# A change to a kernel

A Trainium2 kernel in raw Bass. Each change is traced through the code before it is run; then its result is given, and at the end why.

## The inputs

The reference program's inputs, by name, type and shape:

~~~text
x: float32 [3125, 256]
src: int32 [50000]
dst: int32 [50000]
edge_weight: float32 [50000]
edge_weight_n2: float32 [50000]
L0_gnn_W1: float32 [4, 64, 256]
L0_gnn_a1: float32 [4, 128]
L0_gnn_W2: float32 [256, 256]
L0_gnn_a2: float32 [512]
L1_gnn_gamma: float32 [256]
L1_gnn_beta: float32 [256]
L1_gnn_W_in: float32 [256, 256]
L1_gnn_b_in: float32 [256]
L1_gnn_W_out: float32 [256, 256]
L1_gnn_b_out: float32 [256]
L1_gnn_W_x2i: float32 [512, 512]
L1_gnn_b_x2i: float32 [512]
L1_gnn_W_h2h: float32 [256, 512]
~~~

## The kernel

This version passes the check below. Parts that the changes do not touch are left out, as marked.

~~~python
import concourse.bass as bass
from concourse import mybir
from contextlib import ExitStack, contextmanager
F32, I32, BF16, U32 = mybir.dt.float32, mybir.dt.int32, mybir.dt.bfloat16, mybir.dt.uint32
ALU, ACT, AX = mybir.AluOpType, mybir.ActivationFunctionType, mybir.AxisListType
N, D, E = 3125, 256, 50000
HEADS, HID = 4, 64
TN = 125
NT = N // TN
CH = 128
SH = 14
EC = 392
EP = EC * CH
IQ, IP = 4, 104
NI = IQ * IP
G = 8
NG = NI // G
RB = 16
RING = 8
# ... lines 20 to 25 left out
class Chain:
    def __init__(self, eng, sem):
        self.eng, self.sem, self.done, self.here, self.turn, self.per = eng, sem, 0, 0, None, 0
    def step(self, ins):
        ins.then_inc(self.sem, 1)
        self.here += 1
    def wait(self, back=0):
        n = self.done + self.here - back
        self.eng.wait_ge(self.sem, n if self.turn is None else self.turn * self.per + n)
# ... lines 35 to 44 left out
        self.turn, self.done, self.here = None, self.done + turns * per, 0
class Flow:
    def __init__(self, hbuf, res, s_tr, s_h, s_zc, s_w):
        self.hbuf, self.res, self.s_tr, self.s_h, self.s_zc, self.s_w = hbuf, res, s_tr, s_h, s_zc, s_w
@contextmanager
def turns_of(eng, turns, chain=None, per=0):
# ... lines 51 to 53 left out
    else:
        with chain.loop(turns, per) as i:
            yield i
def alternate(eng, count, step, chain=None, per=0):
    with turns_of(eng, count // 2, chain, 2 * per) as i:
        step(i * 2, 0, i)
# ... lines 60 to 76 stand in the diff
    ctx = ExitStack()
    with ctx:
        held = []
        def sem(name):
            held.append(nc.alloc_semaphore(name=name))
            return held[-1]
        def end_stage():
            with nc.Block() as block:
                @block.gpsimd
                def _(pool):
                    nc.clear_and_free_semaphores(held)
            held.clear()
        def fence(block, name, engines=("sync", "scalar", "tensor", "vector")):
            s_here = sem(name)
            for which in engines:
                def program(eng):
                    eng.drain().then_inc(s_here, 1)
                    eng.wait_ge(s_here, len(engines))
                {"sync": block.sync, "scalar": block.scalar, "tensor": block.tensor,
                 "vector": block.vector, "gpsimd": block.gpsimd}[which](program)
        def sb(name, shape, dt=F32, scope=ctx):
            return scope.enter_context(nc.sbuf_tensor(name, shape, dt))
        def dram(name, shape, dt=F32):
            return nc.dram_tensor(name, shape, dt, kind="Internal").ap()
        rec_half = dram("rec_half", (EP, 4))
        rec_src = dram("rec_src", (EP, 4))
# ... lines 103 to 108 left out
        fin_tab, fout_tab = dram("fin_tab", (N, D)), dram("fout_tab", (N, D))
        bank = [ctx.enter_context(nc.psum_tensor(f"bank{i}", [128, 512], F32)) for i in range(8)]
# ... lines 111 to 113 left out
        ident = sb("ident", [128, 128])
        below = sb("below", [128, 128])
        ones = sb("ones", [128, 128])
        eps = sb("eps", [128, 1])
        KD = D // 128
        x_sb = sb("x_sb", [TN, NT, D])
        x_flat = x_sb[:].rearrange("p t d -> p (t d)")
        acc = sb("acc", [TN, NT * (D + HEADS)])
        w_aug = [sb(f"w_aug{i}", [128, KD, D + 2 * HEADS]) for i in range(2)]
        cnt_s = sb("cnt_s", [128, NT])
        cnt_d = sb("cnt_d", [128, NT])
        place_i = sb("place_i", [128, EC], I32)
        rec_s = sb("rec_s", [128, EC, 4])
# ... lines 127 to 131 left out
                    "weight": sb(name + "_weight", [128, NI]), "tiles": sb(name + "_tiles", [1, NI], I32)}
        it_s, it_d = item_arrays("src"), item_arrays("dst")
# ... lines 134 to 145 left out
        w_all = sb("w_all", [128, NI * HEADS])
        def scatter(name, pool, rec, to, first, last, ready=None):
# ... lines 148 to 185 left out
        def rank(name, tmp):
            digit, equal, run, place, tot, cnt, incl, off = tmp
            s_tot, s_sum, s_turn = sem(name + "_tot"), sem(name + "_sum"), sem(name + "_turn")
            def vector(dve, c, rec, low, buckets):
# ... lines 190 to 202 left out
                def count(b, i):
                    c.step(v.tensor_tensor_scan(run[:, i, :], equal[:, i, :], equal[:, i, :], off[:, bass.ds(b, 1)], ALU.add, ALU.bypass))
                def take(i):
                    c.step(v.copy_predicated(place[:], equal[:, i, :].bitcast(U32), run[:, i, :]))
# ... lines 207 to 234 left out
        with ExitStack() as scope:
# ... lines 236 to 251 left out
            s_iota, s_const, s_x, s_pad, s_in, s_c = (sem(k) for k in ("iota", "const", "in_x", "pad", "in_edges", "order_c"))
# ... lines 253 to 288 left out
                def _(pool):
                    for t, pattern, per in ((part, [[0, 1]], 1), (col, [[1, 128]], 0), (item_no, [[1, IQ]], IQ)):
                        nc.gpsimd.iota(t[:], pattern, base=0, channel_multiplier=per,
                                       allow_small_or_imprecise_dtypes=True).then_inc(s_iota, 1)
# ... lines 293 to 350 left out
                def _(act):
                    act.wait_ge(s_wt, 2)
                    for i, heads in enumerate((HEADS, 1)):
                        for k in range(KD):
                            nc.scalar.activation(w_aug[i][:, k, 0:D], bank[2 + 3 * i + k][:, 0:D], ACT.Copy)
                            nc.scalar.activation(w_aug[i][:, k, D:D + 2 * heads], bank[4 + 3 * i][:, k * 2 * heads:(k + 1) * 2 * heads], ACT.Copy)
# ... lines 357 to 376 left out
                def _(pe):
                    flag = pe.value_load(disorder[0:1, 0:1], min_val=0, max_val=1)
                    with pe.If(flag != 0):
                        for i in range(2):
                            passes[i][1](pe, TN if i == 0 else NT)
                @block.gpsimd
                def _(pool):
                    flag = pool.value_load(disorder[0:1, 0:1], min_val=0, max_val=1)
                    with pool.If(flag != 0):
                        for i in range(2):
                            pool.wait_ge(s_pl, i + 1)
                            scatter(f"sort{i}", pool, rec_u, rec_dst if i else rec_half, 0, EC // (2 * SH))
                            pool.sem_inc(s_sc, 1)
                @block.sync
                def _(sp):
                    flag = sp.value_load(disorder[0:1, 0:1], min_val=0, max_val=1)
                    with sp.If(flag != 0):
                        sp.wait_ge(s_sc, 1)
                        sp.dma_start(rec_u[:], rec_half.rearrange("(p j) f -> p j f", p=128)).then_inc(s_re, 16)
                        sp.wait_ge(s_re, 16)
            end_stage()
        def items(block, scope, name, which, recs, counts, it, attention):
            t25 = [sb(f"{name}_b{i}", [128, NT], F32, scope) for i in range(8)]
            start, end, sc, ec, n, ib, dl, tmp = t25
# ... lines 401 to 406 left out
            rows = sb(name + "_rows", [IP, IQ, CH * 4], F32, scope)
# ... lines 408 to 416 left out
            s_c, s_j, s_rows, s_t, s_tl, s_rw, s_tr, s_ed, s_b = (sem(name + k) for k in (
# ... lines 418 to 421 left out
            def _(dve):
# ... lines 423 to 461 left out
                if attention:
                    k2 = rows[:].rearrange("p q (s f) -> p (q s) f", f=4)[:, :, 0]
                    L = IQ * CH
# ... lines 465 to 485 left out
            def _(pool):
                pool.wait_ge(s_j, 1)
                for q in range(IQ):
                    nc.gpsimd.indirect_dma_start(rows[:, q, :], None, recs.rearrange("(c s) f -> c (s f)", s=CH),
                                                 bass.IndirectOffsetOnAxis(ap=jcol_i[:, q:q + 1], axis=0)).then_inc(s_rows, 16)
# ... lines 491 to 509 left out
            def _(pe):
                pe.wait_ge(s_rw, 1)
                for b, t in enumerate((loc, oth, wg, hi)):
                    for q in range(IQ):
                        nc.tensor.transpose(bank[b][:, q * IP:(q + 1) * IP], t[:, q, :], ident[0:IP, 0:IP])
                pe.drain().then_inc(s_tr, 1)
        def row_stats(block, name):
            s_c, s_v, s_q = sem(name + "_c"), sem(name + "_v"), sem(name + "_q")
# ... lines 518 to 535 left out
            def _(act):
                act.wait_ge(s_v, 1)
                nc.scalar.activation(rstd[:], rstd[:], ACT.Sqrt, bias=eps[0:TN, :]).then_inc(s_q, 1)
        def project(block, scope, name, srcs, weights, bias, width, func, finish, store, prepare=None, act_ahead=None):
            K = KD * srcs
            s_h, s_tr, s_ht, s_z, s_zc, s_c = (sem(name + k) for k in ("_h", "_tr", "_ht", "_z", "_zc", "_c"))
            s_w = [sem(name + f"_w{b}") for b in range(2)]
            hbuf = sb(name + "_hbuf", [TN, 2, K * 128], F32, scope)
            h_t = sb(name + "_h_t", [128, 2, K, TN], F32, scope)
            res = sb(name + "_res", [TN, 2, width], F32, scope)
            nb = (K + 3) // 4
            flow = Flow(hbuf=hbuf, res=res, s_tr=s_tr, s_h=s_h, s_zc=s_zc, s_w=s_w)
            def product(b):
                return bank[4 + b][0:TN, 0:width]
            @block.vector
            def _(dve):
                dve.sem_inc(s_h, 2)
                prepare(dve, Chain(dve, s_c), flow)
            @block.tensor
            def _(pe):
                pe.sem_inc(s_tr, 2)
                pe.sem_inc(s_z, 2)
                def ahead(n, b, r):
                    pe.wait_ge(s_h, n + 3)
                    pe.wait_ge(s_ht, n + 1)
                    for k in range(K):
                        last = nc.tensor.transpose(bank[2 * b + k // 4][:, (k % 4) * TN:(k % 4 + 1) * TN],
                                                   hbuf[:, b, k * 128:(k + 1) * 128], ident[0:TN, 0:TN])
                    last.then_inc(s_tr, 1)
                def behind(n, b, r):
                    pe.wait_ge(s_ht, n + 3)
                    pe.wait_ge(s_zc, n + 1)
                    for k in range(K):
# ... lines 569 to 575 stand in the diff
            def _(act):
                act.sem_inc(s_ht, 2)
                act.sem_inc(s_zc, 2)
                if act_ahead is not None:
                    act_ahead(act, 0, 0)
                def ahead(n, b, r):
                    if act_ahead is not None:
                        act_ahead(act, n + 1, 1 - b)
                    act.wait_ge(s_tr, n + 3)
                    act.wait_ge(s_z, n + 1)
                    for k in range(nb):
                        m = min(4, K - 4 * k)
                        last = nc.scalar.activation(h_t[:, b, 4 * k:4 * k + m, :],
                                                    bank[2 * b + k][:, 0:m * TN].rearrange("p (k n) -> p k n", k=m), func)
                    last.then_inc(s_ht, 1)
                def behind(n, b, r):
                    act.wait_ge(s_z, n + 3)
                    act.wait_ge(s_w[b], r * 16 + 16)
                    finish(act, n, product(b), res[:, b, :]).then_inc(s_zc, 1)
                skewed(act, NT, ahead, behind)
            @block.sync
            def _(sp):
                for b in range(2):
                    sp.sem_inc(s_w[b], 16)
                alternate(sp, NT, lambda n, b, r: store(sp, n, b, flow))
                for b in range(2):
                    sp.wait_ge(s_w[b], 16 + 16 * ((NT + 1 - b) // 2))
# ... lines 603 to 609 left out
        def table_store(table):
            def store(sp, n, b, flow):
                sp.wait_ge(flow.s_zc, n + 3)
                sp.dma_start(table[bass.ds(n * TN, TN), :], flow.res[:, b, 0:D]).then_inc(flow.s_w[b], 16)
            return store
        def split_tables(block, name, heads):
            s_c = sem(name)
# ... lines 617 to 626 left out
        def edge_softmax(block, scope, name, H):
            s_lo, s_l, s_sum, s_c = (sem(name + k) for k in ("_sel", "_look", "_sum", "_c"))
# ... lines 629 to 634 left out
            prod = sb(name + "_prod", [128, G, H, NT], F32, scope)
# ... lines 636 to 643 left out
            def _(sp):
                sp.sem_inc(s_lo, 2)
                def step(n, b, r):
                    sp.wait_ge(s_lo, n + 1)
                    sp.dma_start(rows_l[:, b, :], rows_of(row_local, n)).then_inc(s_r[b], 16)
                    sp.dma_start(rows_o[:, b, :], rows_of(row_other, n)).then_inc(s_r[b], 16)
                alternate(sp, NG, step)
# ... lines 651 to 679 left out
            def _(pe):
                pe.sem_inc(s_l, 2)
                def step(n, b, r):
# ... lines 683 to 692 left out
                    for k in range(G):
                        last = nc.tensor.matmul(bank[4 + b][:, k * 3 * H:(k + 1) * 3 * H], sel_l[0:TN, b, k * CH:(k + 1) * CH],
# ... lines 695 to 698 left out
            L = IQ * CH
# ... lines 700 to 702 left out
            res = sb(name + "_res", [IP, H, L], F32, scope)
# ... lines 704 to 737 left out
            def _(act):
                act.wait_ge(s_1, 1)
                for h in range(H):
                    nc.scalar.activation(e_t[:, h, :], bank[h][0:IP, :], ACT.Copy)
                act.drain().then_inc(s_2, 1)
            @block.vector
            def _(dve):
# ... lines 745 to 752 left out
                dve.drain().then_inc(s_3, 1)
# ... lines 754 to 760 left out
                dve.drain().then_inc(s_5, 1)
# ... lines 762 to 768 left out
                dve.drain().then_inc(s_7, 1)
                dve.wait_ge(s_8, 1)
                for h in range(H):
                    c(v.tensor_tensor(e_all[:, h, :].rearrange("e (p q) -> e q p", q=IQ),
                                      e_all[:, h, :].rearrange("e (p q) -> e q p", q=IQ),
                                      bank[h][:, 0:NI].rearrange("e (q p) -> e q p", q=IQ), ALU.subtract))
            fence(block, name + "_f2")
# ... lines 776 to 787 stand in the diff
                rows = sb(name + "_rowb", [128, RB, D + 1], F32, scope)
# ... lines 789 to 794 stand in the diff
                        def turn(i, begin=False):
                            for g in range(IXB):
                                pool.wait_ge(s_ix, i * IXB + (g + 1))
                                pool.sem_inc(s_turn, 1)
                                for k in range(g * G, (g + 1) * G):
                                    if k % 4 == 0 and not (begin and k < RB):
                                        used = i * UN + (k + 4 - RB)
                                        if heads == 1:
                                            pool.wait_ge(s_mm, used + RING)
                                        else:
                                            pool.wait_ge(s_use, used)
                                            pool.wait_ge(s_half, used)
                                        pool.sem_inc(s_turn, 1)
                                    nc.gpsimd.indirect_dma_start(rows[:, k % RB, 0:D], None, table,
                                                                 bass.IndirectOffsetOnAxis(ap=ix[:, k:k + 1], axis=0)).then_inc(s_g[k % RB], 16)
# ... lines 810 to 813 left out
                    def _(act):
                        def indices(i, g, begin=False):
                            if not begin:
                                act.wait_ge(s_mm, (i - 1) * UN + ((g + 1) * G + RING))
                            nc.scalar.activation(ix[:, g * G:(g + 1) * G], it["index"][:, bass.ds((i * IXB + g) * G, G)], ACT.Copy).then_inc(s_ix, 1)
                        def scale(n, k, r):
                            act.wait_ge(s_g[k], r * 16 + 16)
                            act.wait_ge(s_mm, n + 1)
                            for h in range(HH):
                                last = nc.scalar.activation(scaled[:, k % RING, h * HID:(h + 1) * HID], rows[:, k, h * HID:(h + 1) * HID],
                                                            ACT.Copy, scale=w_all[:, bass.ds(n * HEADS + h, 1)])
                            last.then_inc(s_half, 1)
# ... lines 826 to 834 stand in the diff
                            with act.Fori(0, NI // UN - 1) as i:
                                for g in range(IXB):
                                    for k in range(g * G, (g + 1) * G):
                                        scale(i * UN + k, k % RB, i * (UN // RB) + k // RB)
                                    if g >= 1:
                                        indices(i + 1, g - 1)
                                indices(i + 1, IXB - 1)
                            i = NI // UN - 1
                            for k in range(UN):
                                scale(i * UN + k, k % RB, i * (UN // RB) + k // RB)
                    @block.vector
                    def _(dve):
                        nc.vector.memset(into, 0.0)
                        nc.vector.memset(rows[:, :, D:D + 1], 1.0)
# ... lines 849 to 855 stand in the diff
                            if heads == 1:
                                nc.vector.tensor_scalar(o, col[:, 0:TN], it["local"][:, bass.ds(n, 1)],
                                                        weight[:, bass.ds(n, 1)], ALU.is_equal, ALU.mult).then_inc(s_sel, 1)
                            else:
                                nc.vector.tensor_scalar(o, col[:, 0:TN], it["local"][:, bass.ds(n, 1)],
                                                        None, ALU.is_equal).then_inc(s_sel, 1)
                                dve.wait_ge(s_g[k], r * 16 + 16)
                                wv = w_all[:, bass.ds(n * HEADS + HH, HEADS - HH)]
                                nc.vector.tensor_tensor(scaled[:, k % RING, HH * HID:].rearrange("e (h o) -> e h o", o=HID),
                                                        rows[:, k, HH * HID:D].rearrange("e (h o) -> e h o", o=HID),
                                                        wv.unsqueeze(2).to_broadcast([128, HEADS - HH, HID]), ALU.mult).then_inc(s_use, 1)
                        def tiles_of(n):
                            return nc.values_load_multi_w_load_instructions(
                                it["tiles"][0:1, bass.ds(n, RB)], engines=[mybir.EngineType.DVE], min_val=0, max_val=NT - 1,
# ... lines 870 to 878 stand in the diff
                        with dve.Fori(0, turns - 1) as i:
                            tiles = tiles_of(i * RB)
                            for k in range(RB):
                                make(i * RB + (k + LEAD), (k + LEAD) % RB, i + (k + LEAD) // RB)
                                add(i * RB + k, k, tiles[k])
                        at = (turns - 1) * RB
                        tiles = tiles_of(at)
                        for k in range(RB):
                            if k + LEAD < RB:
                                make(at + k + LEAD, k + LEAD, turns - 1)
# ... lines 889 to 911 stand in the diff
                nc.vector.tensor_scalar(flow.hbuf[:, b, :], x_flat[:, bass.ds(n * D, D)], mean[:, bass.ds(n, 1)], rstd[:, bass.ds(n, 1)],
                                        ALU.subtract, ALU.mult).then_inc(flow.s_h, 1)
            alternate(dve, NT, step)
        with ExitStack() as scope:
            with nc.Block() as block:
                with ExitStack() as inner:
                    items(block, inner, "id", 1, rec_dst, cnt_d, it_d, True)
                @block.gpsimd
                def _(pool):
                    scatter("sc1", pool, rec_s, rec_src, 0, part1)
# ... lines 922 to 933 left out
        W = D + HEADS
        aggregate("ag1", z_tab, it_d, W, acc[:], heads=HEADS)
        with ExitStack() as scope:
# ... lines 937 to 941 left out
            def prep_elu(dve, c, flow):
# ... lines 943 to 945 left out
                def ahead(n, b, r):
# ... lines 947 to 952 left out
                def behind(n, b, r):
                    dve.wait_ge(flow.s_tr, n + 1)
                    dve.wait_ge(s_ex, n + 1)
                    c.wait(0 if isinstance(n, int) and n == NT - 1 else 2)
                    v.tensor_tensor(flow.hbuf[:, b, :], up[:, b, :], ex[:, b, :], ALU.add).then_inc(flow.s_h, 1)
# ... lines 958 to 963 left out
            with nc.Block() as block:
                @block.gpsimd
                def _(pool):
                    scatter("sc2", pool, rec_s, rec_src, part1, part2)
                with ExitStack() as inner:
                    project(block, inner, "pr2", 1, w_aug[1], None, D + 2, ACT.Copy, attention_finish(1), table_store(z2_tab),
                            prepare=prep_elu, act_ahead=exp_step)
# ... lines 971 to 976 left out
        W_ = D + 1
        aggregate("ag2", z2_tab, it_d, W_, acc[:, 0:NT * W_], weight=w_all)
        hb = sb("hb", [TN, NT, D])
        hb_flat = hb[:].rearrange("p t d -> p (t d)")
        a_out = sb("a_out", [TN, NT * D])
        sq = a_out[:].rearrange("p (t d) -> p t d", d=D)
# ... lines 983 to 995 stand in the diff
                               (vec[:, 1, :], beta.rearrange("(o d) -> o d", o=1).to_broadcast([TN, D])),
                               (w_io[:, :, 0:D], W_in.rearrange("(k p) n -> p k n", p=128)),
# ... lines 998 to 1008 stand in the diff
                a3 = acc[:, 0:NT * W_].rearrange("p (t w) -> p t w", w=W_)
                c(nc.vector.tensor_scalar(spread[:], a3[:, :, D], 1e-30, None, ALU.max))
                c(nc.vector.reciprocal(spread[:], spread[:]))
                c(nc.vector.tensor_tensor(a3[:, :, 0:D], a3[:, :, 0:D], spread[:].unsqueeze(2).to_broadcast([TN, NT, D]), ALU.mult))
                c(nc.vector.tensor_tensor(x_sb[:], x_sb[:], a3[:, :, 0:D], ALU.add))
            row_stats(block, "st2")
            @block.vector
            def _(dve):
# ... lines 1017 to 1024 left out
                c(v.tensor_scalar(hb[:], hb[:], 0.0, None, ALU.max))
                dve.drain().then_inc(s_v, 1)
                dve.wait_ge(s_p, 1)
                c(v.tensor_scalar(vec[:, 2, :], bank[0][0:TN, 0:D], 1.0 / N, None, ALU.mult))
                c(v.tensor_tensor(hb[:], hb[:], tall(2), ALU.subtract))
                c(v.tensor_tensor(sq, hb[:], hb[:], ALU.mult))
                dve.drain().then_inc(s_v, 1)
# ... lines 1032 to 1040 stand in the diff
            @block.scalar
            def _(act):
                act.wait_ge(s_v, 3)
                nc.scalar.activation(vec[:, 3, :], vec[:, 3, :], ACT.Sqrt, bias=eps[0:TN, :]).then_inc(s_q, 1)
            @block.tensor
            def _(pe):
                for i, (t, s) in enumerate(((hb[:], s_p), (sq, s_p2))):
                    pe.wait_ge(s_v, i + 1)
                    for k in range(NT):
                        last = nc.tensor.matmul(bank[i][0:TN, 0:D], ones[0:TN, 0:TN], t[:, k, :], start=(k == 0), stop=(k == NT - 1))
                    last.then_inc(s, 1)
            fence(block, "f7")
            def prep_copy(dve, c, flow):
                def step(n, b, r):
                    dve.wait_ge(flow.s_tr, n + 1)
                    nc.vector.tensor_copy(flow.hbuf[:, b, :], hb_flat[:, bass.ds(n * D, D)]).then_inc(flow.s_h, 1)
                alternate(dve, NT, step)
            def io_finish(act, n, product, res):
                return nc.scalar.activation(res, product, ACT.Copy)
            s_w2 = sem("fout_w")
            def io_store(sp, n, b, flow):
                sp.wait_ge(flow.s_zc, n + 3)
                sp.dma_start(fout_tab[bass.ds(n * TN, TN), :], flow.res[:, b, D:2 * D]).then_inc(s_w2, 16)
                sp.wait_ge(s_w2, n * 16 + 16)
                sp.dma_start(fin_tab[bass.ds(n * TN, TN), :], flow.res[:, b, 0:D]).then_inc(flow.s_w[b], 16)
# ... lines 1066 to 1104 stand in the diff
        "L1_gnn_W_x2i", "L1_gnn_b_x2i", "L1_gnn_W_h2h"]
def kernel(**inputs):
    import numpy as np
    import concourse.bacc as bacc
    from concourse.bass_utils import run_bass_kernel_spmd
    nc = bacc.Bacc("TRN2", target_bir_lowering=False, num_devices=1)
    arrays, args = {}, []
# ... lines 1112 to 1119 left out
~~~

## The check

Each version is built for the chip and then run in the instruction-level simulator with its race detector on. The run must end, and the outputs must be finite and agree with the reference within bounds. A version can fail by a data race, a semaphore race, a deadlock, NaN or inf, wrong values, a read of memory that it has not written, or a refusal by the build. The simulator fills memory that was never written with NaN and refuses most reads of bytes that still belong to an earlier tile.

## Change 1, to the kernel above

~~~diff
--- before.py
+++ after.py
@@ -60,17 +60,18 @@
         step(i * 2 + 1, 1, i)
     if count % 2:
         step(count - 1, 0, count // 2)
-def skewed(eng, count, ahead, behind, chain=None, per=0):
-    ahead(0, 0, 0)
-    pairs = (count - 1) // 2 - 1
+def skewed(eng, count, ahead, behind, chain=None, per=0, lead=1):
+    for n in range(lead):
+        ahead(n, n % 2, n // 2)
+    pairs = (count - lead) // 2 - 1
     with turns_of(eng, pairs, chain, 2 * per) as i:
-        ahead(i * 2 + 1, 1, i)
+        ahead(i * 2 + lead, 1, i + lead // 2)
         behind(i * 2, 0, i)
-        ahead(i * 2 + 2, 0, i + 1)
+        ahead(i * 2 + (lead + 1), 0, i + (lead + 1) // 2)
         behind(i * 2 + 1, 1, i)
     for n in range(2 * pairs, count):
-        if n + 1 < count:
-            ahead(n + 1, (n + 1) % 2, (n + 1) // 2)
+        if n + lead < count:
+            ahead(n + lead, (n + lead) % 2, (n + lead) // 2)
         behind(n, n % 2, n // 2)
 def build(nc, x, src, dst, edge_weight, edge_weight_n2, W1, a1, W2, a2, gamma, beta,
           W_in, b_in, W_out, b_out, W_x2i, b_x2i, W_h2h, out):
@@ -569,7 +570,7 @@
                         last = nc.tensor.matmul(product(b), h_t[:, b, k, :], weights[:, k, 0:width],
                                                 start=(k == 0), stop=(k == K - 1 and bias is None))
                     if bias is not None:
-                        last = nc.tensor.matmul(product(b), ones[0:1, 0:TN], bias[:], start=False, stop=True)
+                        last = nc.tensor.matmul(product(b), ones16[:], bias, start=False, stop=True)
                     last.then_inc(s_z, 1)
                 skewed(pe, NT, ahead, behind)
             @block.scalar
@@ -776,12 +777,13 @@
             @block.scalar
             def _(act):
                 nc.scalar.activation(w_all[:, 0:NI * H].rearrange("e (n h) -> e h n", h=H), e_all[:], ACT.Exp)
-        def aggregate(name, table, it, W, into, weight=None, heads=1):
+        def aggregate(name, table, it, W, into, weight=None, heads=1, beside=None):
             s_g = [sem(name + f"_g{k}") for k in range(RB)]
             s_ix, s_half, s_use, s_sel, s_mm, s_add, s_z, s_turn = (
                 sem(name + k) for k in ("_ix", "_half", "_use", "_sel", "_mm", "_add", "_z", "_turn"))
             IXB = 4
             UN = IXB * G
+            BANKS = RING if beside is None else RING // 2
             HH = heads // 2
             with ExitStack() as scope:
                 ix = sb(name + "_ixb", [128, UN], I32, scope)
@@ -789,6 +791,7 @@
                 sel = sb(name + "_selb", [128, RING, TN], F32, scope)
                 scaled = sb(name + "_scl", [128, RING, D], F32, scope) if heads > 1 else None
                 with nc.Block() as block:
+                    other = None if beside is None else beside(block, scope)
                     @block.gpsimd
                     def _(pool):
                         pool.wait_ge(s_z, 1)
@@ -826,9 +829,33 @@
                         if heads == 1:
                             for g in range(IXB):
                                 indices(0, g, True)
-                            with act.Fori(1, NI // UN) as i:
-                                for g in range(IXB):
-                                    indices(i, g)
+                            if beside is None:
+                                with act.Fori(1, NI // UN) as i:
+                                    for g in range(IXB):
+                                        indices(i, g)
+                            else:
+                                other.free(act)
+                                def with_tiles(i, begin=False):
+                                    m = (i - 1) * 2
+                                    indices(i, 0)
+                                    if not begin:
+                                        other.take(act, m - 1, 1, i - 2)
+                                    other.bring(act, m)
+                                    indices(i, 1)
+                                    other.turned(act, m)
+                                    indices(i, 2)
+                                    other.take(act, m, 0, i - 1)
+                                    other.bring(act, m + 1)
+                                    indices(i, 3)
+                                    other.turned(act, m + 1)
+                                with_tiles(1, True)
+                                with act.Fori(2, NI // UN) as i:
+                                    with_tiles(i)
+                                m = 2 * (NI // UN - 1)
+                                other.bring(act, m)
+                                other.take(act, m - 1, 1, m // 2 - 1)
+                                other.turned(act, m)
+                                other.take(act, m, 0, m // 2)
                         else:
                             for g in range(IXB):
                                 indices(0, g, True)
@@ -849,7 +876,7 @@
                         dve.drain().then_inc(s_z, 1)
                         dve.wait_ge(s_z, 1)
                         dve.sem_inc(s_mm, RING)
-                        dve.sem_inc(s_add, RING)
+                        dve.sem_inc(s_add, BANKS)
                         def make(n, k, r):
                             dve.wait_ge(s_mm, n + 1)
                             o = sel[:, k % RING, :]
@@ -870,9 +897,9 @@
                                 skip_runtime_bounds_check_because="the items' tiles are sums of at most NT marks, less one")[1]
                         def add(n, k, t):
                             dve.wait_ge(s_mm, n + (1 + RING))
-                            dve.wait_ge(s_add, n + RING)
+                            dve.wait_ge(s_add, n + BANKS)
                             o = into[:, bass.ds(t * W, W)]
-                            nc.vector.tensor_tensor(o, o, bank[k % RING][0:TN, 0:W], ALU.add).then_inc(s_add, 1)
+                            nc.vector.tensor_tensor(o, o, bank[k % BANKS][0:TN, 0:W], ALU.add).then_inc(s_add, 1)
                         for k in range(LEAD):
                             make(k, k, 0)
                         turns = NI // RB
@@ -889,23 +916,39 @@
                             add(at + k, k, tiles[k])
                     @block.tensor
                     def _(pe):
-                        with pe.Fori(0, NI // RB) as i:
+                        def product(i, k):
+                            n = i * RB + k
+                            o = bank[k % BANKS][0:TN, :]
+                            pe.wait_ge(s_sel, n + 1)
+                            pe.wait_ge(s_add, n + 1)
+                            if heads == 1:
+                                pe.wait_ge(s_g[k], i * 16 + 16)
+                                nc.tensor.matmul(o[:, 0:W], sel[:, k % RING, :], rows[:, k, 0:W], start=True, stop=True).then_inc(s_mm, 1)
+                            else:
+                                nc.tensor.matmul(o[:, D:W], sel[:, k % RING, :], w_all[:, bass.ds(n * HEADS, HEADS)], start=True, stop=True)
+                                pe.wait_ge(s_use, n + 1)
+                                pe.wait_ge(s_half, n + 1)
+                                nc.tensor.matmul(o[:, 0:D], sel[:, k % RING, :], scaled[:, k % RING, :], start=True, stop=True).then_inc(s_mm, 1)
+                        def turn(i, begin=False, end=False):
                             for k in range(RB):
-                                n = i * RB + k
-                                o = bank[k % RING][0:TN, :]
-                                pe.wait_ge(s_sel, n + 1)
-                                pe.wait_ge(s_add, n + 1)
-                                if heads == 1:
-                                    pe.wait_ge(s_g[k], i * 16 + 16)
-                                    nc.tensor.matmul(o[:, 0:W], sel[:, k % RING, :], rows[:, k, 0:W], start=True, stop=True).then_inc(s_mm, 1)
-                                else:
-                                    nc.tensor.matmul(o[:, D:W], sel[:, k % RING, :], w_all[:, bass.ds(n * HEADS, HEADS)], start=True, stop=True)
-                                    pe.wait_ge(s_use, n + 1)
-                                    pe.wait_ge(s_half, n + 1)
-                                    nc.tensor.matmul(o[:, 0:D], sel[:, k % RING, :], scaled[:, k % RING, :], start=True, stop=True).then_inc(s_mm, 1)
+                                product(i, k)
+                                if other is not None and 2 <= k < 2 + other.steps and not begin:
+                                    other.multiply(pe, i - 1, k - 2)
+                                if other is not None and k == RB - 6 and not end:
+                                    other.transpose(pe, i)
+                        turns = NI // RB
+                        if other is None:
+                            with pe.Fori(0, turns) as i:
+                                turn(i)
+                        else:
+                            other.begin(pe)
+                            turn(0, begin=True)
+                            with pe.Fori(1, turns - 1) as i:
+                                turn(i)
+                            turn(turns - 1, end=True)
                 end_stage()
         ROUNDS = EC // (2 * SH)
-        part1, part2 = 8, 11
+        part1, part2 = 11, ROUNDS
         def prep_norm(dve, c, flow):
             def step(n, b, r):
                 dve.wait_ge(flow.s_tr, n + 1)
@@ -983,13 +1026,15 @@
         vec = sb("vec", [TN, 4, D])
         w_io = sb("w_io", [128, KD, 2 * D])
         w_g = sb("w_g", [128, 3 * KD, 2 * D])
-        b_io = sb("b_io", [1, 2 * D])
-        b_g = sb("b_g", [1, 2 * D])
+        b_all = sb("b_all", [1, 4 * D])
+        b_parts = sb("b_parts", [1, 3, 4 * D], BF16)
+        b_rows = sb("b_rows", [3, 4 * D], BF16)
+        ones16 = sb("ones16", [3, TN], BF16)
+        b_io, b_g = b_rows[:, 0:2 * D], b_rows[:, 2 * D:4 * D]
         s_rc, s_c, s_p, s_p2, s_v, s_q, s_w = (sem("bn" + k) for k in ("_rc", "_c", "_p", "_p2", "_v", "_q", "_w"))
         with nc.Block() as block:
-            @block.gpsimd
-            def _(pool):
-                scatter("sc3", pool, rec_s, rec_src, part2, ROUNDS)
+            with ExitStack() as inner:
+                items(block, inner, "is", 0, rec_src, cnt_s, it_s, False)
             @block.sync
             def _(sp):
                 for to, of in ((vec[:, 0, :], gamma.rearrange("(o d) -> o d", o=1).to_broadcast([TN, D])),
@@ -998,11 +1043,15 @@
                                (w_io[:, :, D:2 * D], W_out.rearrange("(k p) n -> p k n", p=128)),
                                (w_g[:, 0:2 * KD, :], W_x2i.rearrange("(k p) n -> p k n", p=128)),
                                (w_g[:, 2 * KD:3 * KD, :], W_h2h.rearrange("(k p) n -> p k n", p=128)),
-                               (b_io[:, 0:D], b_in.rearrange("(o d) -> o d", o=1)),
-                               (b_io[:, D:2 * D], b_out.rearrange("(o d) -> o d", o=1)),
-                               (b_g[:], b_x2i.rearrange("(o d) -> o d", o=1))):
+                               (b_all[:, 0:D], b_in.rearrange("(o d) -> o d", o=1)),
+                               (b_all[:, D:2 * D], b_out.rearrange("(o d) -> o d", o=1)),
+                               (b_all[:, 2 * D:4 * D], b_x2i.rearrange("(o d) -> o d", o=1))):
                     sp.dma_start(to, of).then_inc(s_w, 16)
                 sp.wait_ge(s_w, 16 * 9)
+                sp.wait_ge(s_v, 4)
+                for k in range(3):
+                    sp.dma_start(b_rows[k:k + 1, :], b_parts[:, k, :]).then_inc(s_w, 16)
+                sp.wait_ge(s_w, 16 * 12)
             @block.vector
             def _(dve):
                 c = Chain(dve, s_rc)
@@ -1032,9 +1081,15 @@
                 dve.wait_ge(s_p2, 1)
                 c(v.tensor_scalar(vec[:, 3, :], bank[1][0:TN, 0:D], 1.0 / N, None, ALU.mult))
                 dve.drain().then_inc(s_v, 1)
+                dve.wait_ge(s_w, 16 * 9)
+                v.memset(ones16[:], 1.0)
+                for k in range(3):
+                    c(v.tensor_copy(b_parts[:, k, :], b_all[:]))
+                    if k < 2:
+                        c(v.tensor_tensor(b_all[:], b_all[:], b_parts[:, k, :], ALU.subtract))
+                dve.drain().then_inc(s_v, 1)
                 dve.wait_ge(s_q, 1)
                 c(v.reciprocal(vec[:, 3, :], vec[:, 3, :]))
-                dve.wait_ge(s_w, 16 * 9)
                 c(v.tensor_tensor(vec[:, 3, :], vec[:, 3, :], vec[:, 0, :], ALU.mult))
                 c(v.tensor_tensor(hb[:], hb[:], tall(3), ALU.mult))
                 c(v.tensor_tensor(hb[:], hb[:], tall(1), ALU.add))
@@ -1066,39 +1121,148 @@
             with ExitStack() as inner:
                 project(block, inner, "fp", 1, w_io, b_io, 2 * D, ACT.Copy, io_finish, io_store, prepare=prep_copy)
         end_stage()
+        aggregate("ag3", fin_tab, it_d, D, acc[:, 0:NT * D], weight=it_d["weight"])
+        gate_tab = dram("gate_tab", (N, 2 * D))
+        class Beside:
+            K = 2 * KD
+            steps = 2 * KD + 1
+            def __init__(self, block, scope):
+                self.rows = sb("gate_rows", [TN, self.K * 128], F32, scope)
+                self.cols = sb("gate_cols", [128, self.K, TN], F32, scope)
+                self.res = sb("gate_res", [TN, 2, 2 * D], F32, scope)
+                self.s_in, self.s_tr, self.s_ht, self.s_z, self.s_res = (
+                    sem("gate" + k) for k in ("_in", "_tr", "_cols", "_prod", "_res"))
+                self.s_w = [sem(f"gate_w{b}") for b in range(2)]
+                @block.sync
+                def _(sp):
+                    for b in range(2):
+                        sp.sem_inc(self.s_w[b], 16)
+                    def step(m, b, r):
+                        sp.wait_ge(self.s_res, m + 2)
+                        sp.dma_start(gate_tab[bass.ds(m * TN, TN), :], self.res[:, b, :]).then_inc(self.s_w[b], 16)
+                    alternate(sp, NT, step)
+                    for b in range(2):
+                        sp.wait_ge(self.s_w[b], 16 + 16 * ((NT + 1 - b) // 2))
+            def free(self, act):
+                act.sem_inc(self.s_ht, 1)
+                act.sem_inc(self.s_res, 1)
+            def bring(self, act, m):
+                act.wait_ge(self.s_tr, m + 1)
+                for i, of in enumerate((acc[:, 0:NT * D], hb_flat)):
+                    last = nc.scalar.activation(self.rows[:, i * D:(i + 1) * D], of[:, bass.ds(m * D, D)], ACT.Copy)
+                last.then_inc(self.s_in, 1)
+            def turned(self, act, m):
+                act.wait_ge(self.s_tr, m + 2)
+                act.wait_ge(self.s_z, m + 1)
+                nc.scalar.activation(self.cols[:], bank[6][:, 0:self.K * TN].rearrange("p (k n) -> p k n", k=self.K), ACT.Copy).then_inc(self.s_ht, 1)
+            def take(self, act, m, b, r):
+                act.wait_ge(self.s_z, m + 2)
+                act.wait_ge(self.s_w[b], r * 16 + 16)
+                nc.scalar.activation(self.res[:, b, :], bank[7][0:TN, :], ACT.Copy).then_inc(self.s_res, 1)
+            def begin(self, pe):
+                pe.sem_inc(self.s_tr, 1)
+                pe.sem_inc(self.s_z, 1)
+            def transpose(self, pe, m):
+                pe.wait_ge(self.s_in, m + 1)
+                pe.wait_ge(self.s_ht, m + 1)
+                for k in range(self.K):
+                    last = nc.tensor.transpose(bank[6][:, k * TN:(k + 1) * TN], self.rows[:, k * 128:(k + 1) * 128], ident[0:TN, 0:TN])
+                last.then_inc(self.s_tr, 1)
+            def multiply(self, pe, m, step):
+                if step == 0:
+                    pe.wait_ge(self.s_ht, m + 2)
+                    pe.wait_ge(self.s_res, m + 1)
+                    nc.tensor.matmul(bank[7][0:TN, :], ones16[:], b_g, start=True, stop=False)
+                    return
+                k = step - 1
+                w_row = k if k < KD else k + KD
+                last = nc.tensor.matmul(bank[7][0:TN, :], self.cols[:, k, :], w_g[:, w_row, :], start=False, stop=(k == self.K - 1))
+                if k == self.K - 1:
+                    last.then_inc(self.s_z, 1)
+        aggregate("ag4", fout_tab, it_s, D, a_out[:], weight=it_s["weight"], beside=Beside)
         with ExitStack() as scope:
+            rows = sb("gru_rows", [TN, 2, D], F32, scope)
+            cols = sb("gru_cols", [128, 2, KD, TN], F32, scope)
+            base = sb("gru_base", [TN, 2, 2 * D], F32, scope)
+            total = sb("gru_total", [TN, 2, 2 * D], F32, scope)
+            gate = sb("gru_gate", [TN, 2, 2 * D], F32, scope)
+            outb = sb("gru_outb", [TN, 2, D], F32, scope)
+            s_in, s_tr, s_ht, s_z, s_sum, s_gate, s_fin, s_out, s_c = (sem("gru" + k) for k in (
+                "_in", "_tr", "_cols", "_prod", "_sum", "_gate", "_fin", "_out", "_c"))
+            s_ld, s_st = ([sem(f"gru_{k}{b}") for b in range(2)] for k in ("load", "store"))
             with nc.Block() as block:
-                items(block, scope, "is", 0, rec_src, cnt_s, it_s, False)
-            end_stage()
-        aggregate("ag3", fin_tab, it_d, D, acc[:, 0:NT * D], weight=it_d["weight"])
-        aggregate("ag4", fout_tab, it_s, D, a_out[:], weight=it_s["weight"])
-        with ExitStack() as scope:
-            outb = sb("outb", [TN, 2, D], F32, scope)
-            s_go = sem("gru_out")
-            def prep_gru(dve, c, flow):
-                v = nc.vector
-                def ahead(n, b, r):
-                    dve.wait_ge(flow.s_tr, n + 1)
-                    for i, s in enumerate((acc[:, 0:NT * D], a_out[:], hb_flat)):
-                        last = v.tensor_copy(flow.hbuf[:, b, i * D:(i + 1) * D], s[:, bass.ds(n * D, D)])
-                    last.then_inc(flow.s_h, 1)
-                def behind(n, b, r):
-                    dve.wait_ge(flow.s_zc, n + 3)
-                    dve.wait_ge(flow.s_w[b], r * 16 + 16)
-                    o, gate, new = outb[:, b, :], flow.res[:, b, 0:D], flow.res[:, b, D:2 * D]
-                    c(v.tensor_tensor(o, hb_flat[:, bass.ds(n * D, D)], new, ALU.subtract))
-                    c(v.tensor_tensor(o, o, gate, ALU.mult))
-                    c(v.tensor_tensor(o, o, new, ALU.add))
-                    v.tensor_tensor(o, o, x_flat[:, bass.ds(n * D, D)], ALU.add).then_inc(s_go, 1)
-                skewed(dve, NT, ahead, behind, c, 3)
-            def gates(act, n, product, res):
-                nc.scalar.activation(res[:, 0:D], product[:, 0:D], ACT.Sigmoid)
-                return nc.scalar.activation(res[:, D:2 * D], product[:, D:2 * D], ACT.Tanh)
-            def out_store(sp, n, b, flow):
-                sp.wait_ge(s_go, n + 1)
-                sp.dma_start(out[bass.ds(n * TN, TN), :], outb[:, b, :]).then_inc(flow.s_w[b], 16)
-            with nc.Block() as block:
-                project(block, scope, "gr", 3, w_g, b_g, 2 * D, ACT.Copy, gates, out_store, prepare=prep_gru)
+                @block.sync
+                def _(sp):
+                    for b in range(2):
+                        sp.sem_inc(s_st[b], 16)
+                    def load(n, b, r):
+                        sp.wait_ge(s_sum, n + 1)
+                        sp.dma_start(base[:, b, :], gate_tab[bass.ds(n * TN, TN), :]).then_inc(s_ld[b], 16)
+                    def store(n, b, r):
+                        sp.wait_ge(s_out, n + 1)
+                        sp.dma_start(out[bass.ds(n * TN, TN), :], outb[:, b, :]).then_inc(s_st[b], 16)
+                    skewed(sp, NT, load, store)
+                    for b in range(2):
+                        sp.wait_ge(s_st[b], 16 + 16 * ((NT + 1 - b) // 2))
+                @block.gpsimd
+                def _(pool):
+                    def bring(n, b, r):
+                        pool.wait_ge(s_tr, n + 1)
+                        nc.gpsimd.tensor_copy(rows[:, b, :], a_out[:, bass.ds(n * D, D)]).then_inc(s_in, 1)
+                    def residual(n, b, r):
+                        pool.wait_ge(s_fin, n + 3)
+                        nc.gpsimd.tensor_tensor(outb[:, b, :], outb[:, b, :], x_flat[:, bass.ds(n * D, D)], ALU.add).then_inc(s_out, 1)
+                    skewed(pool, NT, bring, residual, lead=3)
+                @block.tensor
+                def _(pe):
+                    pe.sem_inc(s_tr, 2)
+                    pe.sem_inc(s_z, 2)
+                    def turn(n, b, r):
+                        pe.wait_ge(s_in, n + 1)
+                        pe.wait_ge(s_ht, n + 1)
+                        for k in range(KD):
+                            last = nc.tensor.transpose(bank[b][:, k * TN:(k + 1) * TN], rows[:, b, k * 128:(k + 1) * 128], ident[0:TN, 0:TN])
+                        last.then_inc(s_tr, 1)
+                    def product(n, b, r):
+                        pe.wait_ge(s_ht, n + 3)
+                        pe.wait_ge(s_sum, n + 1)
+                        for k in range(KD):
+                            last = nc.tensor.matmul(bank[2 + b][0:TN, :], cols[:, b, k, :], w_g[:, KD + k, :], start=(k == 0), stop=(k == KD - 1))
+                        last.then_inc(s_z, 1)
+                    skewed(pe, NT, turn, product)
+                @block.scalar
+                def _(act):
+                    act.sem_inc(s_ht, 2)
+                    act.sem_inc(s_gate, 2)
+                    def turned(n, b, r):
+                        act.wait_ge(s_tr, n + 3)
+                        act.wait_ge(s_z, n + 1)
+                        nc.scalar.activation(cols[:, b], bank[b][:, 0:KD * TN].rearrange("p (k n) -> p k n", k=KD), ACT.Copy).then_inc(s_ht, 1)
+                    def gates(n, b, r):
+                        act.wait_ge(s_sum, n + 3)
+                        act.wait_ge(s_fin, n + 1)
+                        nc.scalar.activation(gate[:, b, 0:D], total[:, b, 0:D], ACT.Sigmoid)
+                        nc.scalar.activation(gate[:, b, D:2 * D], total[:, b, D:2 * D], ACT.Tanh).then_inc(s_gate, 1)
+                    skewed(act, NT, turned, gates)
+                @block.vector
+                def _(dve):
+                    dve.sem_inc(s_sum, 2)
+                    dve.sem_inc(s_fin, 2)
+                    c = Chain(dve, s_c)
+                    v = nc.vector
+                    def totals(n, b, r):
+                        dve.wait_ge(s_z, n + 3)
+                        dve.wait_ge(s_ld[b], r * 16 + 16)
+                        dve.wait_ge(s_gate, n + 1)
+                        v.tensor_tensor(total[:, b, :], base[:, b, :], bank[2 + b][0:TN, :], ALU.add).then_inc(s_sum, 1)
+                    def state(n, b, r):
+                        dve.wait_ge(s_gate, n + 3)
+                        dve.wait_ge(s_st[b], r * 16 + 16)
+                        o, keep, new = outb[:, b, :], gate[:, b, 0:D], gate[:, b, D:2 * D]
+                        c(v.tensor_tensor(o, hb_flat[:, bass.ds(n * D, D)], new, ALU.subtract))
+                        c(v.tensor_tensor(o, o, keep, ALU.mult))
+                        v.tensor_tensor(o, o, new, ALU.add).then_inc(s_fin, 1)
+                    skewed(dve, NT, totals, state, c, 2)
             end_stage()
 _INS = ["x", "src", "dst", "edge_weight", "edge_weight_n2", "L0_gnn_W1", "L0_gnn_a1", "L0_gnn_W2", "L0_gnn_a2",
         "L1_gnn_gamma", "L1_gnn_beta", "L1_gnn_W_in", "L1_gnn_b_in", "L1_gnn_W_out", "L1_gnn_b_out",
~~~

### Trace

1. The diff, in order.
- `skewed`: gains `lead`, default 1.
- `project`: bias matmul reads `ones16[:]` and `bias` as an access pattern.
- `aggregate`: gains `beside`; `BANKS` is 4 with it, 8 without; `s_add` preset, add banks and PE banks follow.
- ACT of `aggregate`: `with_tiles` adds bring, turned and take work. PE: multiply and transpose on banks 7 and 6.
- `part1, part2` become 11 and 14; "sc3" goes.
- Stage "bn": `b_all`, `b_parts`, `b_rows`, `ones16`; `items("is")` moves in; `s_v` reaches 4, `s_w` 192.
- `Beside`: `gate_rows`, `gate_cols`, `gate_res`, `gate_tab`, seven semaphores.
- Final GRU stage rewritten over five engines, banks 0 to 3.

2. `skewed`, lead 1: pairs = 24//2-1 = 11, as before. Lead 3: pairs = 22//2-1 = 10. Ahead 0, 1, 2 run first; trip 0 runs ahead 3, behind 0, ahead 4, behind 1; trip 9 runs ahead 21, behind 18, ahead 22, behind 19. The tail n = 20..24 adds ahead 23 and 24. Every index occurs once, with right parity.

3. Scatter: ROUNDS = 392//28 = 14. "sc1" covers 0..10 and "sc2" 11..13. Both blocks precede "bn", where `items` gathers from `rec_src`. Coverage is complete before the read.

4. Bias. Are the three rows exact enough and written in time? DVE waits `s_w` 144 after nine loads. It copies `b_all` to bf16, subtracts, copies again, subtracts, copies: three bf16 parts hold about 24 bits. The drain makes `s_v` 4 (earlier drains give 1, 2, 3). SP waits 4, issues three DMAs into partitions 0, 1, 2 of `b_rows`, and waits 192. DVE's 144 wait precedes `s_v` 4, so later increments cannot satisfy it early. `fence(block, "f7")` follows SP's wait, and "fp" reads after it. Each bias matmul has both operands bf16, K=3, M=125, N=512, fp32 PSUM. ACT still waits `s_v` 3 for the square root, on `vec` only. No cycle exists between SP and DVE.

5. `items("is")` beside "bn". Its programs are added to each engine first and wait only on each other, so they cannot wait on "bn". Its buffers close with `inner`; the next visible `sb` allocations come in "fp" after the fence. The fence leaves out gpsimd, so is a Pool gather still live there? The consumer of `s_rows` is in a left-out part; the gathered rows must be read before `s_rw`, on which PE waits.
PE's transposes write banks 0 to 3, then "bn" PE writes banks 0 and 1 after `s_v` 1. If DVE reads the items banks, program order before the `s_v` drain closes it. That reader is left out and stays undecided.

6. `BANKS` = 4. `s_add` starts at 4; product n waits n+1, hence adds 0..n-4 are done, exactly the previous user of bank n%4. RB = 16 is a multiple of 4. `add` waits n+4, all earlier adds. DVE's make(n+LEAD) waits for matmul n+LEAD-8, which needs add n+LEAD-12, already past since LEAD is at most the ring. Banks 6 and 7 are untouched by the ring.

7. `Beside`, first trips. Presets: `s_tr`, `s_z`, `s_ht`, `s_res` are 1.
- ACT: `indices(1,0)` waits `s_mm` 16, eight products. bring(0) waits `s_tr` 1 and raises `s_in` to 1.
- PE turn 0, k=10: transpose(0) waits `s_in` 1, `s_ht` 1; then `s_tr` 2.
- ACT: `indices(1,1)` waits 24, 16 products; turned(0) waits `s_tr` 2, `s_z` 1; `s_ht` 2.
- PE turn 1, k=2..6: multiply(0) waits `s_ht` 2, `s_res` 1; steps 0..4 are bias and K=4 products; `s_z` 2.
- ACT: `indices(1,2)` waits 32, 24 products, past k=7 of turn 1. take(0) waits `s_z` 2. bring(1) precedes `indices(1,3)`, which needs 32 products and therefore transpose(1): its `s_in` 2 is already available.
Could ACT starve the index supply? While it waits for take(0), indices up to item 47 exist and PE needs only 22. turned(1) waits on item 26. No cycle.

8. Middle and last. For i=2, m=2: 40 products include multiply(1), which needs `s_ht` 3 from turned(1) and `s_res` 2 from take(0), both earlier on ACT. For i=12, m=22; it ends with turned(23). Then bring(24), take(23,1,11), turned(24), take(24,0,12). PE transposes 24 at turn 24 and multiplies 24 at turn 25; turn 25 has `end=True`. All 25 tiles pass. SP step m waits `s_res` m+2; final waits are 224 and 208, matching 13 and 12 stores.

9. Are single buffers reused safely? `rows`: bring(m) waits `s_tr` m+1, m transposes. `cols`: turned waits m products. Bank 6: transpose waits m turned. Bank 7: multiply waits m takes. `res[b]`: `s_w[b]` at 16r+16. Each closes. Bank 6 takes 4*125 = 500 columns. The Trainium skill's PSUM page makes `first_mm` clear only its own bank, so the open group in bank 7 survives products in banks 0..3.

10. Weights: old k order was acc 0,1; a_out 2,3; hb 4,5. `w_row` gives 0,1,4,5 for acc and hb; the GRU uses `KD + k` = 2,3 for `a_out`. The sum is the same. `acc` was finished in "ag3", an earlier block, and `hb` is not written.

11. GRU cycle test. Pool: bring 0,1,2,3, residual 0, bring 4. bring(3) needs `s_tr` 4, transpose 1. PE: turn 0,1, product 0, turn 2, product 1, turn 3, product 2. ACT: turned 0,1, gates 0, turned 2. DVE: totals 0,1, state 0, totals 2. State(0) needs gates(0), which needs totals(0), product(0), turned(0). Totals(1) needs product(1), after turn(2), fed by bring(2) and turned(0). bring(4) follows residual(0), needing state(0), which needs none of turn 4. With bring three ahead and turn one ahead, later trips repeat this. SP: load(2) follows store(0), which needs residual(0); totals(2) comes after state(0) anyway.

12. GRU reuse. `total` by `s_gate` n+1, `gate` by `s_fin` n+1, `base` by `s_sum` n+1, `outb` by `s_st[b]` 16r+16, `cols` by `s_z` n+1. Banks 0,1 pass between PE and ACT, 2,3 between PE and DVE. The chain has two counted instructions per state, matching `c, 2`. Pool touches only SBUF, as the PSUM page demands. Load n+2 starts after totals n, so no two loads of one buffer share an open count.

13. Space: persistent growth is 12288 - 4096 = 8192 bytes of bias columns, plus `ones16`, 250; "ag4" adds 2048 + 2000 + 4096 = 8144. The printed large arrays leave room; the full total cannot be formed.

14. No fault is found in printed lines. The riskiest new access is the bank 7 rewrite by multiply(m), closed by `pe.wait_ge(self.s_res, m + 1)`. The residue is the left-out reader of the items banks and the space total. The forecast is a pass.

Verdict before the run: it passes the check (chance of passing: 77 in 100).

### Result

The version passed the check.

## Why change 1 passed

A near version deadlocked:

~~~text
DeadlockException: Deadlock detected!
simulate(): machine quiescent with 5 timeline(s) still parked — deadlock:
  Core 0: PL waits for DVE, DVE waits for PE, PE waits for PL.
  The program has branches, so an instruction said to be still to come may never run.
  Core 0: PL is stuck at I-10669 (FusedRegOps, just before kernel.py:1213): gru_fin (Sem106) is 2 and must be >= 3. DVE I-10076 (TensorTensor, kernel.py:1263) would add 1, but comes 10 instructions after I-10674, where DVE is stuck; 4 more instructions would add to it.
[cut]
~~~

From that version to this one:

~~~diff
--- before.py
+++ after.py
@@ -61,15 +61,16 @@
     if count % 2:
         step(count - 1, 0, count // 2)
-def skewed(eng, count, ahead, behind, chain=None, per=0):
-    ahead(0, 0, 0)
-    pairs = (count - 1) // 2 - 1
+def skewed(eng, count, ahead, behind, chain=None, per=0, lead=1):
+    for n in range(lead):
+        ahead(n, n % 2, n // 2)
+    pairs = (count - lead) // 2 - 1
     with turns_of(eng, pairs, chain, 2 * per) as i:
-        ahead(i * 2 + 1, 1, i)
+        ahead(i * 2 + lead, 1, i + lead // 2)
         behind(i * 2, 0, i)
-        ahead(i * 2 + 2, 0, i + 1)
+        ahead(i * 2 + (lead + 1), 0, i + (lead + 1) // 2)
         behind(i * 2 + 1, 1, i)
     for n in range(2 * pairs, count):
-        if n + 1 < count:
-            ahead(n + 1, (n + 1) % 2, (n + 1) // 2)
+        if n + lead < count:
+            ahead(n + lead, (n + lead) % 2, (n + lead) // 2)
         behind(n, n % 2, n // 2)
 def build(nc, x, src, dst, edge_weight, edge_weight_n2, W1, a1, W2, a2, gamma, beta,
@@ -1212,5 +1213,5 @@
                         pool.wait_ge(s_fin, n + 3)
                         nc.gpsimd.tensor_tensor(outb[:, b, :], outb[:, b, :], x_flat[:, bass.ds(n * D, D)], ALU.add).then_inc(s_out, 1)
-                    skewed(pool, NT, bring, residual)
+                    skewed(pool, NT, bring, residual, lead=3)
                 @block.tensor
                 def _(pe):
~~~

The place most likely to break is the order in which Pool runs `bring` and `residual` in the last stage. PE issues turn 2 before product 1. DVE issues totals 1 before state 0. So residual 0, whose `pool.wait_ge(s_fin, n + 3)` needs state 0, depends on product 1, hence on turn 2, hence on bring 2. `skewed(pool, NT, bring, residual, lead=3)` issues brings 0 to 3 before residual 0. Bring 3 waits only for `s_tr` 4, which is the preset 2 plus turns 0 and 1, so it cannot block. Each later trip shifts the same order by two.

The near version calls `skewed(pool, NT, bring, residual)` and issues brings 0 and 1, then residual 0. Bring 2 stands behind it, so turn 2's `pe.wait_ge(self.s_in...)` counterpart in this stage, `pe.wait_ge(s_in, n + 1)`, never reaches 3. The message agrees: `gru_fin` is 2, its preset, and must be 3. PL waits for DVE, DVE for PE, PE for PL.

The deciding rule comes from the code: an instruction behind a blocked wait on its own engine is not issued. `b` is the constant 1 for `i * 2 + lead`, so the lead must be odd. An order two ahead also breaks this cycle by hand count (not run).

On a chip. No chip run of this version is shown, and a pass in the simulator leaves that open.

The trace in hindsight. Step 11 decided it: "Totals(1) needs product(1), after turn(2), fed by bring(2)", with bring 2 ahead of residual 0. Step 7 is false in "indices up to item 47 exist": `indices(1, 2)` precedes take 0 and covers items 48 to 55, so they exist up to item 55. PE still needs only item 22, so its conclusion stands. Step 5 rested on a left-out reader of the items banks. Step 6 assumed "LEAD is at most the ring", whose definition is not printed. Step 13's "leave room" was a guess. The pass settles these three for the check. Step 14 ranked the bank 7 rewrite as riskiest, while the near run shows the Pool order was the narrow place; step 11 had already closed it.

To carry over. When a stage is spread over engines that each run a stage ahead, write out every engine's first few steps and check that no engine waits for a late result before issuing the input that this result needs through the others' lookahead.
